# A change to a kernel

A Trainium2 kernel in raw Bass for eight cores. Each change is traced through the code before it is run; then its result is given, and at the end why.

## The inputs

From the reference program:

~~~python
kernel_name = 'mk_recurrent_d1_jaxref_1024_9c03bb'
def setup_inputs(seed: int = 0):
    np.random.seed(seed)
    _w = jnp.asarray
    def _L0_attn_setup():
        import jax, jax.numpy as jnp
        import numpy as np
        EMBED_DIM = 1024
        NUM_HEADS = 16
        HEAD_DIM = EMBED_DIM // NUM_HEADS
        BATCH = 2
        SEQ = 2048
        key = jax.random.key(seed)
        ks = jax.random.split(key, 9)
        f16 = jnp.float16
        def w(k):
            return (jax.random.normal(k, (EMBED_DIM, EMBED_DIM), dtype=jnp.float32) * 0.02).astype(f16)
        def b(k):
            return (jax.random.normal(k, (EMBED_DIM,), dtype=jnp.float32) * 0.02).astype(f16)
        hidden = (jax.random.normal(ks[0], (BATCH, SEQ, EMBED_DIM), dtype=jnp.float32) * 0.5).astype(f16)
        return {'hidden_states': hidden, 'wq': w(ks[1]), 'bq': b(ks[2]), 'wk': w(ks[3]), 'bk': b(ks[4]), 'wv': w(ks[5]), 'bv': b(ks[6]), 'wo': w(ks[7]), 'bo': b(ks[8])}
    _L0_attn_in = _L0_attn_setup()
    def _L0_ffn_setup():
        import jax, jax.numpy as jnp
        import numpy as np
        R = 64
        key = jax.random.key(seed)
        k1, k2, k3 = jax.random.split(key, 3)
        B, S, D_IN, D_OUT = (8, 4096, 1024, 1024)
        x = jax.random.normal(k1, (B, S, D_IN), dtype=jnp.float32)
        weight = jax.random.normal(k2, (D_OUT, D_IN), dtype=jnp.float32) * (1.0 / np.sqrt(D_IN))
        disha = jax.random.normal(k3, (R, D_OUT), dtype=jnp.float32) * 0.01
        return {'x': x, 'weight': weight, 'disha': disha}
    _L0_ffn_in = _L0_ffn_setup()
    _d = {
        "L0_attn_hidden_states": _L0_attn_in["hidden_states"],
        "L0_attn_wq": _L0_attn_in["wq"],
        "L0_attn_bq": _L0_attn_in["bq"],
        "L0_attn_wk": _L0_attn_in["wk"],
        "L0_attn_bk": _L0_attn_in["bk"],
        "L0_attn_wv": _L0_attn_in["wv"],
        "L0_attn_bv": _L0_attn_in["bv"],
        "L0_attn_wo": _L0_attn_in["wo"],
        "L0_attn_bo": _L0_attn_in["bo"],
        "L0_ffn_weight": _L0_ffn_in["weight"],
        "L0_ffn_disha": _L0_ffn_in["disha"],
    }
    _x0 = _d["L0_attn_hidden_states"]
    _d["L0_attn_hidden_states"] = jax.random.normal(jax.random.fold_in(jax.random.key(seed), 1), (8, 2048, 1024), dtype=_x0.dtype)
    del _x0
    return _d
~~~

## The kernel

This version passes the check below.

~~~python
import numpy as np
import concourse.bass as bass
import concourse.mybir as mybir
from concourse.bass_utils import run_bass_kernel_spmd
from contextlib import ExitStack
F32 = mybir.dt.float32
F16 = mybir.dt.float16
AF = mybir.ActivationFunctionType
ALU = mybir.AluOpType
T, E, H, D = 2048, 1024, 16, 64
NP = 128
NTT = T // NP
ECH = E // NP
NTC = 4
NPAIR = H // 2
MM_US = 0.2155
EXP_SET = "natural_log_exp_and_others"
def batches():
    out, u = [], 0
    for tc in range(NTC):
        for p in range(NPAIR):
            for sc in range(0, 4 * tc + 4, 2):
                out.append((tc, p, [(u + i, sc + i, max(0, sc + i - 4 * tc) * NP) for i in range(2)]))
                u += 2
    return out
def fillers(tc):
    n = 4 * tc
    K = [[("K", t, p), ("Q", t, p)] for t in (tc, tc + 1) for p in range(NPAIR)]
    v0, v1 = ([("V", tt, h) for tt in range(n, n + 4)] for h in range(2))
    if tc == 3:
        return (K[2] + K[3] + v1[:2] + K[4] + K[5] + K[6] + K[7] + v1[2:] +
                [("O", tt, h) for tt in range(12) for h in range(2)])
    if tc == 0:
        q = [K[1], K[2], K[3] + v1[:1], K[4] + v1[1:2], K[5] + v1[2:], K[6], K[7], K[8] + K[9]]
    else:
        q = [v0, K[2] + K[3][:1], K[3][1:] + v1[:1], K[4] + v1[1:2], K[5] + v1[2:], K[6], K[7], K[8] + K[9]]
    if tc == 2:
        for i in range(4):
            q[3 + i] = q[3 + i] + [("V", 12 + i, 0)]
    for i in range(4):
        q[i].insert(0, ("LN", n + 4 + i))
        q[i + 1].insert(0, ("T", n + 4 + i))
    for i in range(1, 4):
        q[i][:2] = [q[i][1], q[i][0]]
    for i in range(16):
        if i // 2 == 4 * tc + (i // 2) % 4:
            q[(4 if tc == 0 else 0) + i // 2 % 4].append(("WEFF", i))
    return sum(q, [])
QUOTA = [[23] * NPAIR, [25] * NPAIR, [29] * NPAIR, [56, 56, 26, 37, 37, 37, 36, 35]]
BEHIND = 6
AHEAD = 12
MARGIN = 0.15
GATES = {(1, 5): (0, 1, 2), (1, 7): (3, 4, 5), (2, 2): (6, 7, 8), (2, 7): (9, 10, 11), (3, 1): (12, 13, 14, 15)}
NEVER = float("inf")
def schedule():
    order, tiles = [], []
    bs = batches()
    def whole(kind, *which):
        n = len(tiles)
        tiles.append((kind,) + which)
        order.append(("T", n) + which if kind == "T" else ("MM", n, 0, ECH))
        order.append(("EV", n) + tiles[n])
        if kind == "Q":
            order.append(("WQK", 3))
    order += [("LNS", 0), ("LNR", 0), ("LNA", 0), ("LNS", 1), ("LNR", 1), ("LNS", 2), ("LNR", 2)]
    for tt in range(4):
        whole("T", tt)
        if tt < 3:
            order.append(("LNA", tt + 1))
        if tt == 0:
            order += [("LNS", 3), ("LNR", 3)]
        if tt > 0:
            whole("V", tt - 1, 0)
    whole("V", 3, 0)
    order += [("XL", 4), ("XL", 5), ("WL", 0), ("WL", 1)]
    whole("K", 0, 0)
    whole("Q", 0, 0)
    done = {("tile", len(tiles) - 1): 0.0, ("ev", len(tiles) - 2): 0.5, ("ev", len(tiles) - 1): 1.1,
            ("XL", 4): 4.0, ("XL", 5): 5.0, ("WL", 0): 8.0, ("WL", 1): 9.0, ("WQK", 1): 0.0, ("WQK", 2): 0.0,
            ("WQK", 3): 4.0}
    for n, x in enumerate(tiles):
        done[x] = 0.0 if x[0] != "Q" else 1.1
    for tt in range(4):
        done["LNA", tt] = done["LNS", tt] = done["T-", tt] = 0.0
    free = {"PE": 0.0, "ACT": 0.0, "DVE": 0.0, "POOL": 0.0}
    clock = [0.0]
    def there(what, after=0.0):
        return done.get(what, NEVER) + after <= clock[0]
    def take(engine, us, what, *token):
        free[engine] = clock[0] + us
        done[what] = clock[0] + us
        if token:
            order.append(token)
    unit_batch = {u: b for b, x in enumerate(bs) for u, _, _ in x[2]}
    unit_info = {u: (x[0], x[1], sc, off) for x in bs for u, sc, off in x[2]}
    units = len(unit_info)
    s_next, v_next, e_next, m_next = [0], [0], [0], [0]
    sums, evictions, rests, weff, norms, stores, reloads = [], [], [], [], [], [], []
    loads = []
    queue, cur, given, target = [], [None, 0], [0], [0.0]
    burst, silu = [], [None]
    left = {}
    gates_left = []
    residuals = [(tt, h) for tt in range(12, 16) for h in range(2)]
    last_residual = [0.0]
    masked = [u for u in range(units) if unit_info[u][2] >= 4 * unit_info[u][0]]
    def o_index(tt, h):
        return 2 * tt + h
    def fill_ready():
        n = len(tiles)
        if cur[0] is not None:
            return True
        if not there(("ev", n - 2), 0.3):
            return False
        src = burst if burst and burst[0] == "now" else None
        if src:
            return len(src) > 1 and there(("WEFF", 15), 0.3)
        while queue and queue[0][0] in ("LN", "WEFF"):
            w = queue.pop(0)
            (norms if w[0] == "LN" else weff).append(w[1])
        for j in range(min(3, len(queue))):
            w = queue[j]
            if w[0] in ("LN", "WEFF"):
                break
            ok = (there(("LNA", w[1]), 0.2) if w[0] == "T" else
                  there(("T", w[1]), 0.2) if w[0] == "V" else
                  there(("T", 4 * w[1] + 3), 0.2) and there(("WQK", 8 * w[1] + w[2])) if w[0] in "KQ" else
                  there(("NRM", w[1] // 4 * 8 + 7), 0.3) and there(("WO",)))
            if ok:
                if j and w[0] != "O":
                    queue.insert(0, queue.pop(j))
                    return True
                if not j:
                    return True
        return False
    def fill():
        if cur[0] is None:
            now_burst = burst and burst[0] == "now"
            w = burst.pop(1) if now_burst else queue.pop(0)
            cur[0], cur[1] = len(tiles), 0
            tiles.append(w)
            if w[0] == "T":
                take("PE", 0.62, ("tile", cur[0]), "T", cur[0], w[1])
                done["T-", w[1]] = done["tile", cur[0]]
                evictions.append(cur[0])
                given[0] += 2
                cur[0] = None
                return
        n, a = cur
        take("PE", MM_US, ("mm",), "MM", n, a, a + 1)
        cur[1] = a + 1
        if tiles[n][0] != "G":
            given[0] += 1
        if cur[1] == ECH:
            done["tile", n] = free["PE"]
            evictions.append(n)
            cur[0] = None
            w = tiles[n]
            if w[0] == "Q" and 8 * w[1] + w[2] + 3 < 32:
                order.append(("WQK", 8 * w[1] + w[2] + 3))
                done["WQK", 8 * w[1] + w[2] + 3] = clock[0] + 4.5
            if burst and burst[0] == "now" and len(burst) == 1:
                burst.clear()
            elif burst and burst[0] == "soon" and (w[0] != "G"):
                burst[1] -= 1
    def tensor():
        if burst and burst[0] == "soon" and cur[0] is None and burst[1] <= 0 and not any(
                w == ("V", 14, 1) and burst[2][0] == 12 for w in queue):
            burst[:] = ["now"] + [("G", tt, h) for tt in burst[2] for h in range(2)]
        if burst:
            if fill_ready():
                fill()
            return
        b = s_next[0]
        ready = False
        if b < len(bs):
            tc, p, us = bs[b]
            ready = there(("K", tc, p), 0.3) and there(("Q", tc, p), 0.3) and b - v_next[0] < 3
            if b:
                u = us[0][0]
                ready = ready and there(("E", u - 2), 0.15) and there(("E", u - 1), MARGIN - (512 - us[0][2]) / 2400)
        late = given[0] < target[0] - BEHIND and (queue or cur[0] is not None)
        can = fill_ready()
        if ready and not (late and can):
            tc, p, us = bs[b]
            t = clock[0] + 0.1
            for u, sc, off in us:
                t += (512 - off) / 2400
                done["S", u] = t
            take("PE", t + 0.1 - clock[0], ("S-", b), "S", b)
            s_next[0] += 1
            mine = [x for x in bs if x[:2] == (tc, p)]
            act = [sum(0.22 + 2 * (512 - off) * 0.83e-3 for _, _, off in x[2]) for x in mine]
            target[0] += QUOTA[tc][p] * act[us[0][1] // 2] / sum(act)
            if tc == 3 and p == 0 and us[0][1] == 0:
                order.extend([("XR", 0), ("XR", 1)])
                done["XR", 0] = done["XR", 1] = clock[0] + 4.0
            if us[0][1] == 0:
                queue.extend(left.pop(tc, []))
            return
        b = v_next[0]
        if b < min(s_next[0], len(bs) - 2):
            tc, p, us = bs[b]
            ok = True
            for u, sc, off in us:
                ok = ok and there(("mask", u) if sc >= 4 * tc else ("E", u), 0.2) and there(("V", sc, p // 4), 0.3)
            if us[0][1] == 0 and b:
                ok = ok and there(("NRM", 8 * tc + p - 1), 0.3)
            if ok:
                take("PE", sum(2 * (512 - off) for _, _, off in us) / 2400, ("PV", b), "PV", b)
                v_next[0] += 1
                if us[1][1] == 4 * tc + 3:
                    sums.append(8 * tc + p)
                    done["sums", 8 * tc + p] = free["PE"]
                    if (tc, p) in GATES:
                        burst[:] = ["soon", 1 + (cur[0] is not None), GATES[tc, p]]
                        gates_left[:] = [("G", tt, h) for tt in GATES[tc, p] for h in range(2)]
                return
        if can and given[0] < target[0] + AHEAD:
            fill()
    def scalar():
        if silu[0] == "on":
            if evictions and tiles[evictions[0]][0] == "G" and there(("tile", evictions[0]), 0.2):
                n = evictions.pop(0)
                take("ACT", 0.62, ("ev", n), "EV", n, *tiles[n])
                done[tiles[n]] = free["ACT"]
                gates_left.remove(tiles[n])
                if not gates_left:
                    take("ACT", 0.62 + 1.35, ("exp",), "EXP")
                    silu[0] = None
                    if tiles[n][1] == 15:
                        order.append(("WO",))
                        done["WO",] = clock[0] + 11.0
            return
        for tt in norms[:1]:
            if there(("LNS", tt), 0.1) and ("LNR", tt) not in done:
                take("ACT", 0.6, ("LNR", tt), "LNR", tt)
                return
        u = e_next[0]
        if u < units and there(("S", u), 0.15) and (u < 6 or there(("PV", unit_batch[u - 6]), 0.1)):
            take("ACT", 0.22 + 2 * (512 - unit_info[u][3]) * 0.83e-3, ("E", u), "E", unit_batch[u], u % 2)
            e_next[0] += 1
            return
        if burst and gates_left and e_next[0] == 2 * s_next[0]:
            take("ACT", 1.35, ("silu",), "SILU")
            silu[0] = "on"
    def vector():
        if evictions and tiles[evictions[0]][0] != "G" and there(("tile", evictions[0]), 0.27):
            n = evictions[0]
            w = tiles[n]
            ok = True
            if w[0] == "O":
                m = o_index(w[1], w[2])
                ok = m < 4 or there(("ST", m - 4))
            if w[:2] == ("Q", 2):
                ok = there(("WEFF", 15))
            if ok:
                evictions.pop(0)
                take("DVE", 0.77 if w[0] in "KQ" else 0.71, ("ev", n), "EV", n, *w)
                done[w] = free["DVE"]
                if w == ("Q", 3, 7):
                    order.append(("XF",))
                    done["XF",] = clock[0] + 8.0
                if w == ("V", NTT - 1, 1):
                    order.append(("BO",))
                if w[0] == "O":
                    rests.append((n, w[1], w[2]))
                return
        if sums and there(("sums", sums[0]), 0.27):
            k = sums[0]
            for us, piece in ((1.5, "NRA"), (1.2, "NRB"), (1.45, "NRM")):
                if (piece, k) not in done:
                    take("DVE", us, (piece, k), piece, k)
                    break
            if ("NRM", k) in done:
                sums.pop(0)
            return
        soon = min([done.get(("tile", n), NEVER) + 0.27 for n in evictions[:1]] +
                   [done.get(("sums", k), NEVER) + 0.27 for k in sums[:1]] + [NEVER])
        def room(us):
            return not clock[0] < soon < clock[0] + 0.6 * us
        if norms:
            tt = norms[0]
            if ("LNS", tt) not in done:
                if there(("XL", tt)) and there(("LNA", tt - 2)) and room(1.7):
                    take("DVE", 1.75, ("LNS", tt), "LNS", tt)
                    return
            elif there(("LNR", tt), 0.1) and there(("T-", tt - 1), 0.27) and room(0.65):
                take("DVE", 0.65, ("LNA", tt), "LNA", tt)
                norms.pop(0)
                if tt + 2 < NTT:
                    loads.append(tt + 2)
                return
        if rests:
            n, tt, h = rests[0]
            if there(("XR", tt)) and room(1.55):
                rests.pop(0)
                take("DVE", 1.6, ("OM", n), "OM", n, tt, h)
                stores.append((n, tt, h))
                return
        if weff and there(("WL", weff[0])) and room(0.68):
            i = weff.pop(0)
            take("DVE", 0.7, ("WEFF", i), "WEFF", i)
            if i + 2 < 2 * ECH:
                reloads.append(i + 2)
    def gpsimd():
        if m_next[0] < len(masked):
            u = masked[m_next[0]]
            if there(("E", u), 0.1):
                take("POOL", 0.72, ("mask", u))
                m_next[0] += 1
                return
        open_masks = m_next[0] < len(masked) and masked[m_next[0]] < 2 * s_next[0]
        if residuals and there(("XF",)) and there(("G", 15, 1), 0.1) and not open_masks:
            m = 8 - len(residuals)
            if clock[0] - last_residual[0] > 8.0 and (m < 2 or there(("O", 3, 1))) and (m < 6 or there(("O", 7, 1))):
                take("POOL", 3.0, ("XB", m), "XB", *residuals.pop(0))
                last_residual[0] = clock[0]
    def sync():
        for tt in [tt for tt in loads if there(("LNA", tt - 2), 0.1)]:
            loads.remove(tt)
            order.append(("XL", tt))
            done["XL", tt] = clock[0] + 3.5
        for i in [i for i in reloads if there(("WEFF", i - 2), 0.1)]:
            reloads.remove(i)
            order.append(("WL", i))
            done["WL", i] = clock[0] + 4.0
        for n, tt, h in [x for x in stores if there(("OM", x[0]), 0.1)]:
            stores.remove((n, tt, h))
            order.append(("ST", tt, h))
            done["ST", o_index(tt, h)] = clock[0] + 2.5
            if h == 1 and tt + 2 < 12:
                order.append(("XR", tt + 2))
                done["XR", tt + 2] = clock[0] + 3.5
    for tc in range(NTC):
        left[tc] = fillers(tc)
    while (s_next[0] < len(bs) or v_next[0] < len(bs) - 2 or e_next[0] < units or queue or cur[0] is not None or
           evictions or sums or rests or stores or residuals or m_next[0] < len(masked)):
        for engine, step in (("ACT", scalar), ("DVE", vector), ("POOL", gpsimd), ("PE", tensor)):
            if free[engine] <= clock[0]:
                step()
        sync()
        clock[0] += 0.02
        assert clock[0] < 2000, (s_next, v_next, e_next, queue[:3], cur, evictions, sums, burst, silu)
    last = [len(tiles) + i for i in range(8)]
    tiles += [("O", tt, h) for tt in range(12, 16) for h in range(2)]
    order.append(("PV", len(bs) - 2))
    for n in last[:2]:
        order.append(("MM", n, 0, ECH - 1))
    order += [("PV", len(bs) - 1)]
    for n in last[2:4]:
        order.append(("MM", n, 0, ECH - 1))
    order += [("NRA", 31), ("NRB", 31), ("NRM", 31)]
    for n in last[:4]:
        order.append(("MM", n, ECH - 1, ECH))
    for i, n in enumerate(last):
        if i >= 4:
            order.append(("MM", n, 0, ECH))
        order.append(("EV", n) + tiles[n])
        order.append(("ST",) + tiles[n][1:])
    schedule.us = clock[0]
    return order, tiles
def build_program():
    nc = bass.Bass("TRN2", target_bir_lowering=False)
    x_d = nc.dram_tensor("x", [T, E], F16, kind="ExternalInput").ap()
    wqk_d = nc.dram_tensor("wqk", [NPAIR, NP, 2 * ECH * NP], F16, kind="ExternalInput").ap()
    wv_d = nc.dram_tensor("wv", [2, NP, ECH, 512], F16, kind="ExternalInput").ap()
    wo_d = nc.dram_tensor("wo", [NP, ECH, E], F16, kind="ExternalInput").ap()
    wT_d = nc.dram_tensor("wT", [E, E], F32, kind="ExternalInput").ap()
    disha_d = nc.dram_tensor("disha", [64, E], F32, kind="ExternalInput").ap()
    bqk_d = nc.dram_tensor("bqk", [NP, 2 * ECH], F16, kind="ExternalInput").ap()
    bv_d = nc.dram_tensor("bv", [1, E], F16, kind="ExternalInput").ap()
    bo_d = nc.dram_tensor("bo", [1, E], F16, kind="ExternalInput").ap()
    tri_d = nc.dram_tensor("tri", [NP, NP], F16, kind="ExternalInput").ap()
    eye_d = nc.dram_tensor("eye", [NP, NP], F16, kind="ExternalInput").ap()
    out_d = nc.dram_tensor("out", [T, E], F32, kind="ExternalOutput").ap()
    base = (nc.sbuf_base + 31) // 32 * 32
    top = nc.sbuf_top
    used = 0
    def at(name, shape, dtype, off=None):
        nonlocal used
        per = int(np.prod(shape[1:])) * mybir.dt.size(dtype)
        if off is None:
            off = used
            used += (per + 31) // 32 * 32
        assert base + off + per <= top, (name, off, per, top - base)
        return nc.alloc_sbuf_tensor_at(name, shape, dtype, offset=base + off)
    KT = at("KT", [NP, ECH, T], F16)
    Vp = at("Vp", [NP, NTT, NPAIR, 192], F16)
    XG = at("XG", [NP, NTT + 1, ECH, NP], F16)
    o_QA = used
    QA = [at(f"QA{i}", [NP, ECH, 512], F16) for i in range(NTC - 1)]
    o_weff = used
    Weff = at("Weff", [NP, ECH, E], F16)
    o_wv = used
    wv = at("wv_sb", [NP, 2, ECH, 512], F16)
    wo = at("wo_sb", [NP, ECH, E], F16, o_weff)
    QA.append(at("QA3", [NP, ECH, 512], F16, o_wv))
    esb = [at(f"esb{i}", [NP, 512], F32, o_wv + 8192 + 2048 * i) for i in range(4)]
    o_wqk = used
    wqk = [at(f"wqk{i}", [NP, 2, ECH, NP], F16) for i in range(3)]
    o_PT = used
    PT = [at(f"PT{i}", [NP, 2, 512], F16) for i in range(6)]
    tS = at("tS", [NP, 512], F32)
    rS = at("rS", [NP, 16], F32)
    Rb = at("Rb", [NP, 512], F32)
    xin = [at(f"xin{i}", [NP, E], F16) for i in range(2)]
    xn = at("xn", [NP, E], F16)
    tri = at("tri_sb", [NP, NP], F16)
    eye = at("eye_sb", [NP, NP], F16)
    o_bvo = used
    bvb = at("bvb", [NP, E], F16)
    bob = at("bob", [NP, E], F16, o_bvo)
    st6 = [at(f"st6_{i}", [NP, 12], F32) for i in range(2)]
    mv = [at(f"mv_{i}", [NP, 2], F32) for i in range(2)]
    lnv = [at(f"lnv_{i}", [NP, 1], F32) for i in range(2)]
    rstd = [at(f"rstd_{i}", [NP, 1], F32) for i in range(2)]
    neg2 = at("neg2", [NP, 1], F32)
    epsc = at("epsc", [NP, 1], F32)
    bqk16 = at("bqk16", [NP, 2 * ECH], F16)
    bqk = at("bqk", [NP, 2 * ECH], F32)
    xfirst = [at(f"xfirst{i}", [NP, E], F16, o_PT + 2048 * i) for i in range(4)]
    wbuf = [at(f"wbuf{i}", [NP, 512], F32, o_QA + 2 * 8192 + 2048 * i) for i in range(2)]
    D2 = at("D2", [NP, E], F32, o_QA + 2 * 8192 + 4096)
    xlast = [at(f"xlast{i}", [NP, E], F16, o_wqk + 2048 * i) for i in range(4)]
    elast = [at(f"elast{i}", [NP, 512], F32, o_wqk + 8192 + 2048 * i if i < 2 else o_QA + 2048 * (i - 2))
             for i in range(8)]
    tlast = [at(f"tlast{i}", [NP, 512], F32, o_PT + 2048 * i) for i in range(6)]
    ORDER, TILES = schedule()
    BS = batches()
    UNITS = [(u, tc, p, sc, off) for tc, p, units in BS for u, sc, off in units]
    masks = list(np.cumsum([1 if sc >= 4 * tc else 0 for _, tc, _, sc, _ in UNITS]))
    nth, seen = [], {}
    for t in TILES:
        nth.append(seen.get(t[0], 0))
        seen[t[0]] = nth[-1] + 1
    o_nth = {t[1:]: nth[n] for n, t in enumerate(TILES) if t[0] == "O"}
    BY_DVE = [27, 31]
    BY_POOL = [24, 25, 26, 28, 29, 30]
    tile_no = {t: n for n, t in enumerate(TILES)}
    def bank_of(n):
        k = n - (len(TILES) - 8)
        if k < 0 or k >= 6:
            return n % 2
        return (n % 2) if k < 2 else 2 + (k - 2)
    with ExitStack() as ctx:
        e = ctx.enter_context
        PSS = e(nc.psum_tensor("PSS", [NP, 4, 512], F32))
        PSO = e(nc.psum_tensor("PSO", [NP, 2, 512], F32))
        PSF = e(nc.psum_tensor("PSF", [NP, 2, 512], F32))
        sem = lambda n: e(nc.semaphore(n))
        s_eye, s_tri, s_bqk16, s_bv, s_bo, s_d2 = (sem(n) for n in ("s_eye", "s_tri", "s_bqk16", "s_bv", "s_bo", "s_d2"))
        s_wv = [sem(f"s_wv{i}") for i in range(2)]
        s_wo = sem("s_wo")
        s_wqk = [sem(f"s_wqk{i}") for i in range(3)]
        s_wt = [sem(f"s_wt{i}") for i in range(2)]
        s_xf = [sem(f"s_xf{i}") for i in range(4)]
        s_x = [sem(f"s_x{i}") for i in range(2)]
        s_ones, s_cst, s_cst0, s_weff = sem("s_ones"), sem("s_cst"), sem("s_cst0"), sem("s_weff")
        s_st, s_mv, s_ln, s_rstd, s_xn = (sem(n) for n in ("s_st", "s_mv", "s_ln", "s_rstd", "s_xn"))
        s_xl = sem("s_xl")
        s_tile = sem("s_tile")
        s_ev = {k: sem(f"s_ev{k}") for k in "TVKQGO"}
        s_s, s_exp, s_mask, s_pv = sem("s_s"), sem("s_exp"), sem("s_mask"), sem("s_pv")
        s_turn, s_inv, s_rb, s_nrm = (sem(n) for n in ("s_turn", "s_inv", "s_rb", "s_nrm"))
        s_mul, s_add, s_addp, s_bog, s_xb = (sem(n) for n in ("s_mul", "s_add", "s_addp", "s_bog", "s_xb"))
        s_out = [sem(f"s_out{i}") for i in range(4)]
        s_outlast = sem("s_outlast")
        block = e(nc.Block())
        def ps(n):
            b = bank_of(n)
            return PSF[:, b, :] if b < 2 else PSS[:, b - 2, :]
        psT = [PSF.ap().bitcast(F16)[:, i, :] for i in range(2)]
        tri2 = bass.AP(tri.ap().tensor, tri.ap().offset, [list(tri.ap().ap[0]), [0, 2], [1, NP]])
        spread = bass.AP(rS.ap().tensor, rS.ap().offset, [list(rS.ap().ap[0]), [1, 16], [0, 32]])
        def out_buffer(m):
            return esb[m % 4] if m < 24 else elast[m - 24]
        def keys(tc, ec):
            return XG[:, 4 * tc + 1:4 * tc + 5, ec, :]
        @block.sync
        def sync_program(sp):
            sp.dma_start(out=xfirst[0][:], in_=x_d[0:NP, :]).then_inc(s_xf[0], 16)
            sp.dma_start(out=eye[:], in_=eye_d).then_inc(s_eye, 16)
            for tt in range(1, 3):
                sp.dma_start(out=xfirst[tt][:], in_=x_d[tt * NP:(tt + 1) * NP, :]).then_inc(s_xf[tt], 16)
            sp.dma_start(out=wv[:, 0], in_=wv_d[0]).then_inc(s_wv[0], 16)
            sp.dma_start(out=xfirst[3][:], in_=x_d[3 * NP:4 * NP, :]).then_inc(s_xf[3], 16)
            sp.dma_start(out=bvb[:], in_=bv_d.to_broadcast([NP, E])).then_inc(s_bv, 16)
            sp.dma_start(out=bqk16[:], in_=bqk_d).then_inc(s_bqk16, 16)
            sp.dma_start(out=tri[:], in_=tri_d).then_inc(s_tri, 16)
            for c in range(3):
                sp.dma_start(out=wqk[c][:], in_=wqk_d[c].rearrange(
                    "p (a e o) -> p a e o", a=2, e=ECH)).then_inc(s_wqk[c], 16)
                if c == 1:
                    sp.dma_start(out=wv[:, 1], in_=wv_d[1]).then_inc(s_wv[1], 16)
            for t in ORDER:
                if t[0] == "WQK":
                    c = t[1]
                    sp.wait_ge(s_tile, tile_no["Q", (c - 3) // 8, (c - 3) % 8] + 1)
                    sp.dma_start(out=wqk[c % 3][:], in_=wqk_d[c % 8].rearrange(
                        "p (a e o) -> p a e o", a=2, e=ECH)).then_inc(s_wqk[c % 3], 16)
                elif t[0] == "XL" and t[1] >= 4:
                    tt = t[1]
                    if tt >= 6:
                        sp.wait_ge(s_xn, tt - 1)
                    sp.dma_start(out=xin[tt % 2][:], in_=x_d[tt * NP:(tt + 1) * NP, :]).then_inc(s_x[tt % 2], 16)
                elif t[0] == "WL":
                    i, ec, h = t[1], t[1] // 2, t[1] % 2
                    if i == 0:
                        sp.dma_start(out=D2[0:64, :], in_=disha_d).then_inc(s_d2, 16)
                        sp.dma_start(out=D2[64:128, :], in_=disha_d).then_inc(s_d2, 16)
                    if i >= 2:
                        sp.wait_ge(s_weff, i - 1)
                    sp.dma_start(out=wbuf[h][:], in_=wT_d[ec * NP:(ec + 1) * NP, h * 512:(h + 1) * 512]).then_inc(
                        s_wt[h], 16)
                elif t[0] == "BO":
                    sp.wait_ge(s_ev["V"], 2 * NTT)
                    sp.dma_start(out=bob[:], in_=bo_d.to_broadcast([NP, E])).then_inc(s_bo, 16)
                elif t[0] == "WO":
                    sp.wait_ge(s_tile, tile_no["G", NTT - 1, 1] + 1)
                    sp.dma_start(out=wo[:], in_=wo_d).then_inc(s_wo, 16)
                elif t[0] == "XR":
                    tt = t[1]
                    if tt < 2:
                        sp.wait_ge(s_xn, 15 + tt)
                    else:
                        sp.wait_ge(s_add, 2 * tt - 2)
                    sp.dma_start(out=xin[tt % 2][:], in_=x_d[tt * NP:(tt + 1) * NP, :]).then_inc(s_x[tt % 2], 16)
                elif t[0] == "XF":
                    sp.wait_ge(s_tile, tile_no["Q", 3, 7] + 1)
                    for i in range(4):
                        sp.dma_start(out=xlast[i][:], in_=x_d[(12 + i) * NP:(13 + i) * NP, :]).then_inc(s_xl, 16)
                elif t[0] == "ST":
                    _, tt, h = t
                    m = o_nth[tt, h]
                    if m < 24:
                        sp.wait_ge(s_add, m + 1)
                    elif m in BY_DVE:
                        sp.wait_ge(s_add, 24 + BY_DVE.index(m) + 1)
                    else:
                        sp.wait_ge(s_addp, BY_POOL.index(m) + 1)
                    sp.dma_start(out=out_d[tt * NP:(tt + 1) * NP, h * 512:(h + 1) * 512],
                                 in_=out_buffer(m)[:]).then_inc(s_out[m % 4] if m < 24 else s_outlast, 16)
            for i in range(4):
                sp.wait_ge(s_out[i], 16 * len(range(i, 24, 4)))
            sp.wait_ge(s_outlast, 16 * 8)
        @block.tensor
        def tensor_program(pe):
            pe.wait_ge(s_eye, 16)
            def bank_free(n):
                if n >= 2 and bank_of(n) < 2:
                    before = n - 2 if n < len(TILES) - 2 else n - 6
                    pe.wait_ge(s_ev[TILES[before][0]], nth[before] + 1)
            for t in ORDER:
                if t[0] == "T":
                    _, n, tt = t
                    pe.wait_ge(s_xn, tt + 1)
                    bank_free(n)
                    for j in range(ECH):
                        ins = pe.transpose(psT[n % 2][:, j * NP:(j + 1) * NP], xn[:, j * NP:(j + 1) * NP], eye[:])
                    ins.then_inc(s_tile, 1)
                elif t[0] == "MM":
                    _, n, a, b = t
                    kind, i, j = TILES[n]
                    if a == 0:
                        bank_free(n)
                        if kind == "V":
                            pe.wait_ge(s_ev["T"], i + 1)
                            pe.wait_ge(s_wv[j], 16)
                        elif kind in "KQ":
                            pe.wait_ge(s_ev["T"], 4 * i + 4)
                            pe.wait_ge(s_wqk[(8 * i + j) % 3], 16 * ((8 * i + j) // 3 + 1))
                        elif kind == "G":
                            pe.wait_ge(s_weff, 2 * ECH)
                        else:
                            pe.wait_ge(s_nrm, 2 * (8 * (i // 4) + 8 - (b < ECH)))
                            pe.wait_ge(s_wo, 16)
                            if bank_of(n) >= 2:
                                pe.wait_ge(s_exp, len(UNITS))
                    elif kind == "O" and i >= 12:
                        pe.wait_ge(s_nrm, 64)
                    for ec in range(a, b):
                        if kind == "V":
                            l, r = XG[:, i + 1, ec, :], wv[:, j, ec, :]
                        elif kind == "K":
                            l, r = wqk[(8 * i + j) % 3][:, 0, ec, :], keys(i, ec)
                        elif kind == "Q":
                            l, r = wqk[(8 * i + j) % 3][:, 1, ec, :], keys(i, ec)
                        elif kind == "G":
                            l, r = XG[:, i + 1, ec, :], Weff[:, ec, j * 512:(j + 1) * 512]
                        else:
                            l, r = QA[i // 4][:, ec, i % 4 * NP:(i % 4 + 1) * NP], wo[:, ec, j * 512:(j + 1) * 512]
                        ins = pe.matmul(ps(n), l, r, start=ec == 0, stop=ec == ECH - 1)
                    if b == ECH:
                        ins.then_inc(s_tile, 1)
                elif t[0] == "S":
                    tc, p, units = BS[t[1]]
                    if units[0][1] == 0:
                        pe.wait_ge(s_ev["K"], 8 * tc + p + 1)
                        pe.wait_ge(s_ev["Q"], 8 * tc + p + 1)
                    for i, (u, sc, off) in enumerate(units):
                        if u >= 2:
                            pe.wait_ge(s_exp, u - 1)
                        for h in range(2):
                            ins = pe.matmul(PSS[:, 2 * i + h, off:512],
                                            KT[64 * h:64 * h + 64, p, sc * NP:(sc + 1) * NP],
                                            QA[tc][64 * h:64 * h + 64, p, off:512], start=True, stop=True)
                        ins.then_inc(s_s, 1)
                elif t[0] == "PV":
                    tc, p, units = BS[t[1]]
                    for u, sc, off in units:
                        if sc >= 4 * tc:
                            pe.wait_ge(s_mask, int(masks[u]))
                        else:
                            pe.wait_ge(s_exp, u + 1)
                        pe.wait_ge(s_ev["V"], nth[tile_no["V", sc, p // 4]] + 1)
                        if u == 0:
                            pe.wait_ge(s_ones, 1)
                        first, last = sc == 0, sc == 4 * tc + 3
                        if sc == 0 and u > 0:
                            pe.wait_ge(s_nrm, 2 * (8 * tc + p) - 1)
                        pe.matmul(PSO[:, 0, off:512], Vp[:, sc, p, 0:128], PT[u % 6][:, 0, off:512],
                                  start=first, stop=last)
                        if sc == 0 and u > 0:
                            pe.wait_ge(s_nrm, 2 * (8 * tc + p))
                        pe.matmul(PSO[:, 1, off:512], Vp[:, sc, p, 64:192], PT[u % 6][:, 1, off:512],
                                  start=first, stop=last).then_inc(s_pv, 1)
        @block.vector
        def vector_program(dve):
            for t in ORDER:
                if t[0] == "LNS":
                    tt = t[1]
                    if tt < 4:
                        x = xfirst[tt]
                        dve.wait_ge(s_xf[tt], 16)
                    else:
                        x = xin[tt % 2]
                        dve.wait_ge(s_x[tt % 2], 16 * (tt // 2 - 1))
                    if tt >= 2:
                        dve.wait_ge(s_mv, tt - 1)
                    dve.bn_stats(st6[tt % 2][:, 0:6], x[:, 0:512]).then_inc(s_st, 1)
                    dve.bn_stats(st6[tt % 2][:, 6:12], x[:, 512:1024]).then_inc(s_st, 1)
                    dve.wait_ge(s_st, 2 * tt + 2)
                    if tt >= 2:
                        dve.wait_ge(s_xn, tt - 1)
                    dve.bn_aggr(mv[tt % 2][:], st6[tt % 2][:]).then_inc(s_mv, 1)
                elif t[0] == "LNA":
                    tt = t[1]
                    dve.wait_ge(s_rstd, tt + 1)
                    if tt >= 1:
                        dve.wait_ge(s_tile, tile_no["T", tt - 1] + 1)
                    x = xfirst[tt] if tt < 4 else xin[tt % 2]
                    dve.tensor_scalar(xn[:], x[:], mv[tt % 2][:, 0:1], rstd[tt % 2][:],
                                      ALU.subtract, ALU.mult).then_inc(s_xn, 1)
                elif t[0] == "WEFF":
                    ec, h = t[1] // 2, t[1] % 2
                    c = slice(h * 512, (h + 1) * 512)
                    if t[1] == 0:
                        dve.wait_ge(s_d2, 32)
                    dve.wait_ge(s_wt[h], 16 * (ec + 1))
                    dve.tensor_add(Weff[:, ec, c], wbuf[h][:], D2[:, c]).then_inc(s_weff, 1)
                elif t[0] == "EV" and t[2] == "T" and t[3] >= 4:
                    _, n, _, tt = t
                    dve.wait_ge(s_tile, n + 1)
                    dve.tensor_copy(XG[:, tt + 1, :, :].rearrange("p a b -> p (a b)"), psT[n % 2]).then_inc(s_ev["T"], 1)
                elif t[0] == "EV" and t[2] == "V":
                    _, n, _, tt, h = t
                    if tt + h == 0:
                        dve.wait_ge(s_bv, 16)
                    dve.wait_ge(s_tile, n + 1)
                    v = Vp[:, tt, 4 * h:4 * h + 4, :]
                    v = bass.AP(v.tensor, v.offset, [list(v.ap[0]), [192, 4], [128, 2], [1, 64]])
                    dve.tensor_tensor(v, ps(n).rearrange("p (a b c) -> p a b c", a=4, b=2),
                                      bvb[:, h * 512:(h + 1) * 512].rearrange("p (a b c) -> p a b c", a=4, b=2),
                                      ALU.add).then_inc(s_ev["V"], 1)
                elif t[0] == "EV" and t[2] in "KQ":
                    _, n, kind, tc, p = t
                    if kind == "K" and tc + p == 0:
                        dve.wait_ge(s_bqk16, 16)
                        dve.tensor_copy(bqk[:], bqk16[:]).then_inc(s_cst, 1)
                        dve.wait_ge(s_cst, 1)
                    dve.wait_ge(s_tile, n + 1)
                    if kind == "K":
                        dve.tensor_scalar(KT[:, p, tc * 512:(tc + 1) * 512], ps(n), bqk[:, p:p + 1], None,
                                          ALU.add).then_inc(s_ev["K"], 1)
                    else:
                        if tc == 2 and p == 0:
                            dve.wait_ge(s_weff, 2 * ECH)
                        dve.tensor_scalar(QA[tc][:, p, :], ps(n), bqk[:, 8 + p:9 + p], None,
                                          ALU.add).then_inc(s_ev["Q"], 1)
                elif t[0] == "EV" and t[2] == "O":
                    _, n, _, tt, h = t
                    m = nth[n]
                    c = slice(h * 512, (h + 1) * 512)
                    g = XG[:, tt, 4 * h:4 * h + 4, :].rearrange("p a b -> p (a b)")
                    dve.wait_ge(s_tile, n + 1)
                    dve.wait_ge(s_ev["G"], 2 * tt + h + 1)
                    if m < 24:
                        if m == 0:
                            dve.wait_ge(s_bo, 16)
                        if m >= 4:
                            dve.wait_ge(s_out[m % 4], 16 * (m // 4))
                        dve.tensor_tensor(esb[m % 4][:], ps(n), bob[:, c], ALU.add).then_inc(s_ev["O"], 1)
                    else:
                        if m == 30:
                            dve.wait_ge(s_addp, 2)
                        t_m = tlast[(m - 24) % 6]
                        dve.tensor_tensor(t_m[:], ps(n), g, ALU.mult).then_inc(s_ev["O"], 1)
                        if m in BY_DVE:
                            dve.wait_ge(s_ev["O"], m + 1)
                            dve.wait_ge(s_xb, m - 23)
                            dve.tensor_tensor(out_buffer(m)[:], out_buffer(m)[:], t_m[:], ALU.add).then_inc(s_add, 1)
                elif t[0] == "OM":
                    _, n, tt, h = t
                    m = nth[n]
                    c = slice(h * 512, (h + 1) * 512)
                    g = XG[:, tt, 4 * h:4 * h + 4, :].rearrange("p a b -> p (a b)")
                    dve.wait_ge(s_ev["O"], m + 1)
                    dve.tensor_tensor(esb[m % 4][:], esb[m % 4][:], g, ALU.mult).then_inc(s_mul, 1)
                    dve.wait_ge(s_mul, m + 1)
                    dve.wait_ge(s_x[tt % 2], 16 * (6 + tt // 2 + 1))
                    dve.tensor_tensor(esb[m % 4][:], esb[m % 4][:], xin[tt % 2][:, c], ALU.add).then_inc(s_add, 1)
                elif t[0] == "NRA":
                    k = t[1]
                    tc, p = k // 8, k % 8
                    dve.wait_ge(s_pv, sum(8 * (4 * c + 4) for c in range(tc)) + (p + 1) * (4 * tc + 4))
                    dve.transpose(tS[0:64, :], PSO[64:128, 0, :])
                    dve.transpose(tS[64:128, :], PSO[0:64, 1, :]).then_inc(s_turn, 1)
                elif t[0] == "NRB":
                    k = t[1]
                    dve.wait_ge(s_turn, k + 1)
                    dve.reciprocal(rS[:], tS[:].rearrange("p (a b) -> p a b", b=32)[:, :, 0]).then_inc(s_inv, 1)
                    dve.wait_ge(s_inv, k + 1)
                    dve.transpose(Rb[:], spread).then_inc(s_rb, 1)
                elif t[0] == "NRM":
                    k = t[1]
                    tc, p = k // 8, k % 8
                    dve.wait_ge(s_rb, k + 1)
                    dve.tensor_tensor(QA[tc][0:64, p, :], PSO[0:64, 0, :], Rb[0:64, :],
                                      ALU.mult).then_inc(s_nrm, 1)
                    dve.tensor_tensor(QA[tc][64:128, p, :], PSO[64:128, 1, :], Rb[64:128, :],
                                      ALU.mult).then_inc(s_nrm, 1)
        @block.scalar
        def scalar_program(act):
            act.preload_act_table_set(EXP_SET)
            act.wait_ge(s_cst0, 1)
            for t in ORDER:
                if t[0] == "LNR":
                    tt = t[1]
                    act.wait_ge(s_mv, tt + 1)
                    if tt >= 2:
                        act.wait_ge(s_xn, tt - 1)
                    act.activation(lnv[tt % 2][:], mv[tt % 2][:, 1:2], AF.Ln, bias=epsc[:]).then_inc(s_ln, 1)
                    act.wait_ge(s_ln, tt + 1)
                    act.activation(rstd[tt % 2][:], lnv[tt % 2][:], AF.Exp, scale=-0.5).then_inc(s_rstd, 1)
                elif t[0] == "SILU":
                    act.preload_act_table(AF.Silu)
                elif t[0] == "EXP":
                    act.preload_act_table_set(EXP_SET)
                elif t[0] == "EV" and t[2] == "G":
                    _, n, _, tt, h = t
                    act.wait_ge(s_tile, n + 1)
                    g = XG[:, tt, 4 * h:4 * h + 4, :].rearrange("p a b -> p (a b)")
                    act.activation(g, ps(n), AF.Silu).then_inc(s_ev["G"], 1)
                elif t[0] == "EV" and t[2] == "T" and t[3] < 4:
                    _, n, _, tt = t
                    act.wait_ge(s_tile, n + 1)
                    act.activation(XG[:, tt + 1, :, :].rearrange("p a b -> p (a b)"), psT[n % 2],
                                   AF.Copy).then_inc(s_ev["T"], 1)
                elif t[0] == "E":
                    tc, p, units = BS[t[1]]
                    u, sc, off = units[t[2]]
                    act.wait_ge(s_s, u + 1)
                    if u >= 6:
                        act.wait_ge(s_pv, u - 5)
                    act.activation(PT[u % 6][:, :, off:512], PSS[:, 2 * t[2]:2 * t[2] + 2, off:512],
                                   AF.Exp, bias=neg2[:], scale=0.125).then_inc(s_exp, 1)
        @block.gpsimd
        def gpsimd_program(pool):
            pool.memset(neg2[:], -2.0)
            pool.memset(epsc[:], 1e-5).then_inc(s_cst0, 1)
            pool.wait_ge(s_xn, 4)
            pool.memset(Vp[:, :, :, 64:128].rearrange("p t q c -> p (t q) c"), 1.0).then_inc(s_ones, 1)
            pool.wait_ge(s_tri, 16)
            for t in ORDER:
                if t[0] == "S":
                    tc, p, units = BS[t[1]]
                    for u, sc, off in units:
                        if sc >= 4 * tc:
                            pool.wait_ge(s_exp, u + 1)
                            a = PT[u % 6][:, :, off:off + NP]
                            pool.tensor_tensor(a, a, tri2, ALU.mult).then_inc(s_mask, 1)
                elif t[0] == "XB":
                    _, tt, h = t
                    m = o_nth[tt, h]
                    c = slice(h * 512, (h + 1) * 512)
                    if m == 24:
                        pool.wait_ge(s_bo, 16)
                        pool.wait_ge(s_xl, 64)
                    if m == 26 or m == 30:
                        pool.wait_ge(s_tile, tile_no["O", 3 if m == 26 else 7, 1] + 1)
                    pool.wait_ge(s_ev["G"], 2 * tt + h + 1)
                    g = XG[:, tt, 4 * h:4 * h + 4, :].rearrange("p a b -> p (a b)")
                    pool.tensor_tensor(out_buffer(m)[:], bob[:, c], g, ALU.mult).then_inc(s_bog, 1)
                    pool.wait_ge(s_bog, m - 23)
                    pool.tensor_tensor(out_buffer(m)[:], out_buffer(m)[:], xlast[tt - 12][:, c],
                                       ALU.add).then_inc(s_xb, 1)
                elif t[0] == "EV" and t[2] == "O":
                    _, n, _, tt, h = t
                    m = nth[n]
                    if m in BY_POOL:
                        pool.wait_ge(s_ev["O"], m + 1)
                        pool.tensor_tensor(out_buffer(m)[:], out_buffer(m)[:], tlast[(m - 24) % 6][:],
                                           ALU.add).then_inc(s_addp, 1)
    return nc
def make_inputs(inputs):
    f16 = np.float16
    x = np.asarray(inputs["L0_attn_hidden_states"])
    wq = np.asarray(inputs["L0_attn_wq"])
    wk = np.asarray(inputs["L0_attn_wk"])
    wv = np.asarray(inputs["L0_attn_wv"])
    wo = np.asarray(inputs["L0_attn_wo"])
    bq = np.asarray(inputs["L0_attn_bq"])
    bk = np.asarray(inputs["L0_attn_bk"])
    bv = np.asarray(inputs["L0_attn_bv"])
    bo = np.asarray(inputs["L0_attn_bo"])
    w = np.asarray(inputs["L0_ffn_weight"])
    disha = np.asarray(inputs["L0_ffn_disha"])
    def by_pair(a):
        return a.reshape(NPAIR, NP, ECH, NP).transpose(0, 3, 2, 1)
    def by_row(a):
        return np.ascontiguousarray(a.reshape(E, ECH, NP).transpose(2, 1, 0))
    common = dict(
        wqk=np.ascontiguousarray(np.stack([by_pair(wk), by_pair(wq)], axis=2)).reshape(NPAIR, NP, 2 * ECH * NP),
        wv=np.ascontiguousarray(by_row(wv).reshape(NP, ECH, 2, 512).transpose(2, 0, 1, 3)), wo=by_row(wo),
        wT=np.ascontiguousarray(w.T.astype(np.float32)),
        disha=np.ascontiguousarray(disha.astype(np.float32)),
        bqk=np.ascontiguousarray(np.concatenate([bk.reshape(ECH, NP).T, bq.reshape(ECH, NP).T], axis=1)),
        bv=np.ascontiguousarray(bv.reshape(1, E)),
        bo=np.ascontiguousarray(bo.reshape(1, E)),
        tri=np.triu(np.ones((NP, NP), dtype=f16)),
        eye=np.eye(NP, dtype=f16),
    )
    return [dict(x=np.ascontiguousarray(x[b]), **common) for b in range(8)]
def kernel(**inputs):
    in_maps = make_inputs(inputs)
    nc = build_program()
    res = run_bass_kernel_spmd(nc, in_maps, core_ids=list(range(8)))
    return np.stack([res.results[b]["out"] for b in range(8)], axis=0)
~~~

## The check

Each version is built for the chip and then run in the instruction-level simulator with its race detector on. The run must end, and the outputs must be finite and agree with the reference within bounds. A version can fail by a data race, a semaphore race, a deadlock, NaN or inf, wrong values, a read of memory that it has not written, or a refusal by the build. The simulator fills memory that was never written with NaN and refuses most reads of bytes that still belong to an earlier tile. The race detector takes semaphore waits and drains, with what follows from them, as order. Queue order serves between TensorE's matmuls and transposes, except in the row-tile case below; on another engine it does not order a compute instruction's write after an earlier compute instruction's read, whatever the distance. It also counts as data races, when nothing orders them, two engines on one PSUM bank and 32-partition quadrant, reads included; two matmuls from different row tiles of one tiling mode into one bank and quadrant; and two Pool instructions in which different Q7 cores both read or both write the same 16 partitions, the cores being counted from each operand's start partition. A wait on an engine's compute instruction covers its earlier compute instructions. Most reads of SBUF or PSUM bytes last written under another tensor's name are refused, padding included.

## Change 1, to the kernel above

~~~diff
--- before.py
+++ after.py
@@ -46,10 +46,11 @@
         if i // 2 == 4 * tc + (i // 2) % 4:
             q[(4 if tc == 0 else 0) + i // 2 % 4].append(("WEFF", i))
     return sum(q, [])
+TURNED = (1, 2, 3)
 QUOTA = [[23] * NPAIR, [25] * NPAIR, [29] * NPAIR, [56, 56, 26, 37, 37, 37, 36, 35]]
 BEHIND = 6
 AHEAD = 12
-MARGIN = 0.15
+MARGIN = -0.2
 GATES = {(1, 5): (0, 1, 2), (1, 7): (3, 4, 5), (2, 2): (6, 7, 8), (2, 7): (9, 10, 11), (3, 1): (12, 13, 14, 15)}
 NEVER = float("inf")
 def schedule():
@@ -178,14 +179,14 @@
             ready = there(("K", tc, p), 0.3) and there(("Q", tc, p), 0.3) and b - v_next[0] < 3
             if b:
                 u = us[0][0]
-                ready = ready and there(("E", u - 2), 0.15) and there(("E", u - 1), MARGIN - (512 - us[0][2]) / 2400)
+                ready = ready and there(("E", u - 2), 0.15) and there(("E", u - 1), 0.05 + MARGIN - (512 - us[0][2]) / 2400)
         late = given[0] < target[0] - BEHIND and (queue or cur[0] is not None)
         can = fill_ready()
         if ready and not (late and can):
             tc, p, us = bs[b]
             t = clock[0] + 0.1
             for u, sc, off in us:
-                t += (512 - off) / 2400
+                t = max(t, done.get(("E", u - 2), 0.0) + 0.15) + (512 - off) / 2400
                 done["S", u] = t
             take("PE", t + 0.1 - clock[0], ("S-", b), "S", b)
             s_next[0] += 1
@@ -232,6 +233,10 @@
                         order.append(("WO",))
                         done["WO",] = clock[0] + 11.0
             return
+        for k in sums[:1]:
+            if k // 8 not in TURNED and ("LNK", k) not in done and there(("sums", k), 0.15):
+                take("ACT", 1.9, ("LNK", k), "LNK", k)
+                return
         for tt in norms[:1]:
             if there(("LNS", tt), 0.1) and ("LNR", tt) not in done:
                 take("ACT", 0.6, ("LNR", tt), "LNR", tt)
@@ -241,7 +246,7 @@
             take("ACT", 0.22 + 2 * (512 - unit_info[u][3]) * 0.83e-3, ("E", u), "E", unit_batch[u], u % 2)
             e_next[0] += 1
             return
-        if burst and gates_left and e_next[0] == 2 * s_next[0]:
+        if burst and gates_left and all(("LNK", k) in done or k // 8 in TURNED for k in sums) and e_next[0] == 2 * s_next[0]:
             take("ACT", 1.35, ("silu",), "SILU")
             silu[0] = "on"
     def vector():
@@ -268,15 +273,17 @@
                 return
         if sums and there(("sums", sums[0]), 0.27):
             k = sums[0]
-            for us, piece in ((1.5, "NRA"), (1.2, "NRB"), (1.45, "NRM")):
+            for us, piece in ((1.5, "NRA"), (1.2, "NRB")) * (k // 8 in TURNED) + ((1.45, "NRM"),):
                 if (piece, k) not in done:
-                    take("DVE", us, (piece, k), piece, k)
+                    if piece != "NRM" or k // 8 in TURNED or there(("LNK", k), 0.1):
+                        take("DVE", us, (piece, k), piece, k)
                     break
             if ("NRM", k) in done:
                 sums.pop(0)
-            return
+            if free["DVE"] > clock[0]:
+                return
         soon = min([done.get(("tile", n), NEVER) + 0.27 for n in evictions[:1]] +
-                   [done.get(("sums", k), NEVER) + 0.27 for k in sums[:1]] + [NEVER])
+                   [done.get(("sums" if k // 8 in TURNED else "LNK", k), NEVER) + 0.27 for k in sums[:1]] + [NEVER])
         def room(us):
             return not clock[0] < soon < clock[0] + 0.6 * us
         if norms:
@@ -358,7 +365,6 @@
             order.append(("MM", n, 0, ECH))
         order.append(("EV", n) + tiles[n])
         order.append(("ST",) + tiles[n][1:])
-    schedule.us = clock[0]
     return order, tiles
 def build_program():
     nc = bass.Bass("TRN2", target_bir_lowering=False)
@@ -462,7 +468,8 @@
         s_tile = sem("s_tile")
         s_ev = {k: sem(f"s_ev{k}") for k in "TVKQGO"}
         s_s, s_exp, s_mask, s_pv = sem("s_s"), sem("s_exp"), sem("s_mask"), sem("s_pv")
-        s_turn, s_inv, s_rb, s_nrm = (sem(n) for n in ("s_turn", "s_inv", "s_rb", "s_nrm"))
+        s_turn, s_inv, s_rb, s_nrm, s_lnl, s_lnk = (
+            sem(n) for n in ("s_turn", "s_inv", "s_rb", "s_nrm", "s_lnl", "s_lnk"))
         s_mul, s_add, s_addp, s_bog, s_xb = (sem(n) for n in ("s_mul", "s_add", "s_addp", "s_bog", "s_xb"))
         s_out = [sem(f"s_out{i}") for i in range(4)]
         s_outlast = sem("s_outlast")
@@ -473,6 +480,9 @@
         psT = [PSF.ap().bitcast(F16)[:, i, :] for i in range(2)]
         tri2 = bass.AP(tri.ap().tensor, tri.ap().offset, [list(tri.ap().ap[0]), [0, 2], [1, NP]])
         spread = bass.AP(rS.ap().tensor, rS.ap().offset, [list(rS.ap().ap[0]), [1, 16], [0, 32]])
+        Rs = [tS, Rb]
+        def turned(k):
+            return k + 1 - 8
         def out_buffer(m):
             return esb[m % 4] if m < 24 else elast[m - 24]
         def keys(tc, ec):
@@ -728,17 +738,22 @@
                     dve.transpose(tS[64:128, :], PSO[0:64, 1, :]).then_inc(s_turn, 1)
                 elif t[0] == "NRB":
                     k = t[1]
-                    dve.wait_ge(s_turn, k + 1)
+                    dve.wait_ge(s_turn, turned(k))
                     dve.reciprocal(rS[:], tS[:].rearrange("p (a b) -> p a b", b=32)[:, :, 0]).then_inc(s_inv, 1)
-                    dve.wait_ge(s_inv, k + 1)
+                    dve.wait_ge(s_inv, turned(k))
                     dve.transpose(Rb[:], spread).then_inc(s_rb, 1)
                 elif t[0] == "NRM":
                     k = t[1]
                     tc, p = k // 8, k % 8
-                    dve.wait_ge(s_rb, k + 1)
-                    dve.tensor_tensor(QA[tc][0:64, p, :], PSO[0:64, 0, :], Rb[0:64, :],
+                    if tc in TURNED:
+                        R = Rb
+                        dve.wait_ge(s_rb, turned(k))
+                    else:
+                        R = Rs[k % 2]
+                        dve.wait_ge(s_lnk, k + 1)
+                    dve.tensor_tensor(QA[tc][0:64, p, :], PSO[0:64, 0, :], R[0:64, :],
                                       ALU.mult).then_inc(s_nrm, 1)
-                    dve.tensor_tensor(QA[tc][64:128, p, :], PSO[64:128, 1, :], Rb[64:128, :],
+                    dve.tensor_tensor(QA[tc][64:128, p, :], PSO[64:128, 1, :], R[64:128, :],
                                       ALU.mult).then_inc(s_nrm, 1)
         @block.scalar
         def scalar_program(act):
@@ -775,6 +790,17 @@
                         act.wait_ge(s_pv, u - 5)
                     act.activation(PT[u % 6][:, :, off:512], PSS[:, 2 * t[2]:2 * t[2] + 2, off:512],
                                    AF.Exp, bias=neg2[:], scale=0.125).then_inc(s_exp, 1)
+                elif t[0] == "LNK":
+                    k = t[1]
+                    p = k % 8
+                    act.wait_ge(s_pv, (p + 1) * 4)
+                    if k >= 2:
+                        act.wait_ge(s_nrm, 2 * (k - 1))
+                    R = Rs[k % 2]
+                    act.activation(R[0:64, :], PSO[64:128, 0, :], AF.Ln)
+                    act.activation(R[64:128, :], PSO[0:64, 1, :], AF.Ln).then_inc(s_lnl, 1)
+                    act.wait_ge(s_lnl, k + 1)
+                    act.activation(R[:], R[:], AF.Exp, scale=-1.0).then_inc(s_lnk, 1)
         @block.gpsimd
         def gpsimd_program(pool):
             pool.memset(neg2[:], -2.0)
~~~

### Trace

1. Hunks in order.
- `TURNED = (1, 2, 3)` added; `MARGIN` goes from 0.15 to -0.2.
- `tensor()`: the E(u-1) gate gains 0.05, and the estimated S finish takes E(u-2) into account.
- `scalar()`: emits `("LNK", k)` for k in 0..7; SILU also waits for outstanding LNKs.
- `vector()`: NRA and NRB only for k >= 8, NRM(0..7) after LNK; the return happens only if DVE was taken; `soon` uses the LNK key.
- `schedule.us` removed.
- Semaphores `s_lnl`, `s_lnk` added; `Rs = [tS, Rb]`; `turned(k) = k - 7`.
- NRB and NRM waits renumbered; NRM picks R.
- ACT gets the LNK branch: two Ln reads of PSO, then Exp in place.

2. Do the renumbered counts meet their increments? `s_turn` rises once per NRA, and NRA is now emitted only for k = 8..31. At k=8 `turned` is 1, at k=20 it is 13, at k=31 it is 24; the increments before those waits are 1, 13 and 24. `s_inv` and `s_rb` follow the same count. The hand-appended tail `("NRA", 31), ("NRB", 31), ("NRM", 31)` is in tc 3, which is turned. `s_nrm` still gets two per k from k=0, so the PE waits `2 * (8 * tc + p)` and the O waits up to 64 keep their meaning.

3. Is each token emitted exactly once for k < 8? In `vector()` the tuple times False is empty, leaving `(1.45, "NRM")`. It is taken only if `there(("LNK", k), 0.1)`; then NRM is in `done` and k is popped in the same call. `scalar()` guards with `("LNK", k) not in done` on `sums[0]`. So the order is LNK(k), NRM(k), LNK(k+1). For k=8 the first piece not done is NRA, as before.

4. Does LNK wait for the right PVs? Pair p of tc 0 has sc = 0..3, four units, each with one `s_pv` increment. k=0 waits 4, k=4 waits 20, k=7 waits 32. All complete the pair.

5. Are the values right? `Vp[..., 0:128]` is head-0 values then ones, so PSO[64:128, 0] holds the sum in every row. `Vp[..., 64:192]` is ones then head 1, so PSO[0:64, 1] holds the sum. Ln puts them into R[0:64] and R[64:128]; Exp with scale -1 gives the reciprocal. NRM multiplies PSO[0:64, 0] by R[0:64] and PSO[64:128, 1] by R[64:128]. Heads match. Sums are positive, since each column includes at least its diagonal term. The error is that of two table evaluations, far below fp16 output rounding concerns.

6. Are both functions in the active table? `EXP_SET` holds exp and ln, as the Trainium skill's ScalarE page says. SILU first comes with `GATES` (1, 5), after S of tc 1; the first PV of each pair needs the previous pair's NRM, so LNK 0..7 precede (1,5)'s entry. No Ln runs under the Silu set.

7. Are the ACT operands legal? ScalarE reads PSUM fp32 and writes SBUF fp32, 64 partitions, with starts 64 to 0 and 0 to 64. The Trainium skill does not say that a ScalarE output must start where its input does. N is 512, one bank per read. Default bias is already used by `AF.Exp, scale=-0.5`. The builder's handling of that default for a 64-partition input is not printed; a small doubt remains.

8. Ordering on ACT: Exp reads what both Lns wrote. `act.wait_ge(s_lnl, k + 1)` follows the second Ln's increment, and a wait on an engine's instruction covers the earlier Ln. In-place Exp is elementwise.

9. Reuse of R: LNK(k) writes Rs[k%2], last read by NRM(k-2). k=2 waits `s_nrm` >= 2, which NRM(0) reaches; k=7 waits 12, which NRM(5) reaches. NRM(k-2) itself waited `s_lnk` k-1, so the older Exp is ordered too. k=0 and 1 have no predecessor. tS and Rb lie outside the xfirst/tlast overlays, which end at o_PT + 12288, exactly where tS starts.

10. The hand-over at k=8: NRA(8) writes tS, which NRM(6) read on the same DVE, and DVE queue order does not order that write. NRA(8) waits `s_pv` >= 32 + 8 = 40. PE's first unit of (1,0) waited `s_nrm` >= 15 and then 16 before its increment, so `s_pv` 40 implies NRM(7) finished. NRB(8) writing Rb, read by NRM(7), is covered by the same chain. Removing the tc 0 use of `s_rb` removes no order needed here.

11. PSUM banks: ACT now reads PSO banks 0 and 1. Against PE: PV of pair k+1 into bank 0 waits `s_nrm` >= 2(k+1)-1, NRM(k) waited `s_lnk` k+1, and that lies after both Lns. Bank 1 waits 2(k+1). Against DVE: NRM(k-1) finished before the PVs that LNK(k) waits for. So the three engines take turns.

12. Can PE run S early over scores being read? `MARGIN` lowers only the model's gate; `there` still needs E(u-1) to be in `done`, so its token is already in ORDER. The emitted code keeps `pe.wait_ge(s_exp, u - 1)` per unit, which covers PSS banks 2i and 2i+1. The changed `t` is only an estimate.

13. Deadlock: every emitted wait is on a token already in ORDER. LNK(k) needs PV tokens placed earlier. Pool masks are placed at S, wait for E tokens placed later, but those E need only S and PV(u-6), whose masks come earlier. No cycle with LNK arises, since PV of pair k needs only E tokens before LNK(k). When DVE no longer returns while LNK is pending, it runs LNS, LNA or WEFF whose own inputs are checked; `NEVER` in `soon` makes `room` true.

14. Does the changed timing break a hazard guarded only by the schedule? Gates overwrite XG blocks 12..15 at (3,1), which K/Q(3,7) read. The burst waits until `("V", 14, 1)` leaves the queue, placed after K[7]; the window of three could let V(14,1) overtake K(3,7) if its weights were late. Weights 31 load when Q(3,4) ends plus 4.5; K5, Q5, K6, Q6 take 32 matmuls, 6.9 us, so K(3,7) is ready first. Earlier gates overwrite blocks whose V, K, Q must already be consumed: gate 5 writes block 5 (tile 4), needed by V(4,1), which PV(1,4) onward required. Gates 9..11 after (2,7) overwrite tiles 8..10, needed by then-complete work. These hold whatever the timing.

15. Other overlays: QA2 over wbuf has `dve.wait_ge(s_weff, 2 * ECH)`; xlast and elast wait on `s_tile` counts; xin reloads wait on `s_xn` or `s_add`. Tile banks still need `s_ev` two tiles back, except for the last six tiles. `schedule.us` has no reader.

16. Weighing: no fault found. The riskiest new access is the reuse of tS and Rb across ACT and DVE, with the switch at k=8 closed by `pe.wait_ge(s_nrm, 2 * (8 * tc + p))` behind NRA's `s_pv` wait. The residual risk is an unseen builder rule for the shifted ACT operands or a schedule-dependent hazard. The forecast is a pass.

Verdict before the run: it passes the check (chance of passing: 88 in 100).

### Result

The version passed the check. It also gave the right result on a Trainium2 chip.

## Why change 1 passed

A near version deadlocked:

~~~text
DeadlockException: Deadlock detected!
simulate(): machine quiescent with 5 timeline(s) still parked — deadlock:
  Core 0: DVE waits for an instruction of its own.
  Core 0: DVE is stuck at I-4668 (EventSemaphore, just before kernel.py:745): s_rb (Sem143) is 0 and must be >= 1. DVE I-4813 (StreamTranspose, kernel.py:740) would add 1, but comes 145 instructions after this wait, on the same engine; 23 more instructions would add to it.
[cut]
~~~

From that version to this one:

~~~diff
--- before.py
+++ after.py
@@ -469,5 +469,6 @@
         s_ev = {k: sem(f"s_ev{k}") for k in "TVKQGO"}
         s_s, s_exp, s_mask, s_pv = sem("s_s"), sem("s_exp"), sem("s_mask"), sem("s_pv")
-        s_turn, s_inv, s_rb, s_nrm = (sem(n) for n in ("s_turn", "s_inv", "s_rb", "s_nrm"))
+        s_turn, s_inv, s_rb, s_nrm, s_lnl, s_lnk = (
+            sem(n) for n in ("s_turn", "s_inv", "s_rb", "s_nrm", "s_lnl", "s_lnk"))
         s_mul, s_add, s_addp, s_bog, s_xb = (sem(n) for n in ("s_mul", "s_add", "s_addp", "s_bog", "s_xb"))
         s_out = [sem(f"s_out{i}") for i in range(4)]
@@ -480,4 +481,7 @@
         tri2 = bass.AP(tri.ap().tensor, tri.ap().offset, [list(tri.ap().ap[0]), [0, 2], [1, NP]])
         spread = bass.AP(rS.ap().tensor, rS.ap().offset, [list(rS.ap().ap[0]), [1, 16], [0, 32]])
+        Rs = [tS, Rb]
+        def turned(k):
+            return k + 1 - 8
         def out_buffer(m):
             return esb[m % 4] if m < 24 else elast[m - 24]
@@ -735,15 +739,20 @@
                 elif t[0] == "NRB":
                     k = t[1]
-                    dve.wait_ge(s_turn, k + 1)
+                    dve.wait_ge(s_turn, turned(k))
                     dve.reciprocal(rS[:], tS[:].rearrange("p (a b) -> p a b", b=32)[:, :, 0]).then_inc(s_inv, 1)
-                    dve.wait_ge(s_inv, k + 1)
+                    dve.wait_ge(s_inv, turned(k))
                     dve.transpose(Rb[:], spread).then_inc(s_rb, 1)
                 elif t[0] == "NRM":
                     k = t[1]
                     tc, p = k // 8, k % 8
-                    dve.wait_ge(s_rb, k + 1)
-                    dve.tensor_tensor(QA[tc][0:64, p, :], PSO[0:64, 0, :], Rb[0:64, :],
+                    if tc in TURNED:
+                        R = Rb
+                        dve.wait_ge(s_rb, turned(k))
+                    else:
+                        R = Rs[k % 2]
+                        dve.wait_ge(s_lnk, k + 1)
+                    dve.tensor_tensor(QA[tc][0:64, p, :], PSO[0:64, 0, :], R[0:64, :],
                                       ALU.mult).then_inc(s_nrm, 1)
-                    dve.tensor_tensor(QA[tc][64:128, p, :], PSO[64:128, 1, :], Rb[64:128, :],
+                    dve.tensor_tensor(QA[tc][64:128, p, :], PSO[64:128, 1, :], R[64:128, :],
                                       ALU.mult).then_inc(s_nrm, 1)
         @block.scalar
@@ -782,4 +791,15 @@
                     act.activation(PT[u % 6][:, :, off:512], PSS[:, 2 * t[2]:2 * t[2] + 2, off:512],
                                    AF.Exp, bias=neg2[:], scale=0.125).then_inc(s_exp, 1)
+                elif t[0] == "LNK":
+                    k = t[1]
+                    p = k % 8
+                    act.wait_ge(s_pv, (p + 1) * 4)
+                    if k >= 2:
+                        act.wait_ge(s_nrm, 2 * (k - 1))
+                    R = Rs[k % 2]
+                    act.activation(R[0:64, :], PSO[64:128, 0, :], AF.Ln)
+                    act.activation(R[64:128, :], PSO[0:64, 1, :], AF.Ln).then_inc(s_lnl, 1)
+                    act.wait_ge(s_lnl, k + 1)
+                    act.activation(R[:], R[:], AF.Exp, scale=-1.0).then_inc(s_lnk, 1)
         @block.gpsimd
         def gpsimd_program(pool):
~~~

The easiest break is between the schedule and the emitters. For k = 0..7, `k // 8 not in TURNED`, so ORDER carries `LNK` and `NRM` but no `NRA` or `NRB`.

The near version lacks the emitter lines. Its `NRM` waits `s_rb` at `k + 1` for every k, and it has no `LNK` branch in `scalar_program`. The message shows this: DVE waits for `s_rb` >= 1 at value 0. The only increments come from `dve.transpose(Rb[:], spread)`, one at I-4813 and 23 more, which makes 24, one for each k = 8..31. All stand behind the wait on DVE's own queue, so it can never be met.

Here the first tc takes `dve.wait_ge(s_lnk, k + 1)`, which ACT's Exp raises. The turned ones take `turned(k)`, 1 at k = 8 and 24 at k = 31, matching one increment each of `s_turn`, `s_inv` and `s_rb`. The old `k + 1` would ask 9 at k = 8 where one increment exists (not run alone).

Buffer reuse also holds. `LNK` waits `2 * (k - 1)` on `s_nrm`. NRA(8) waits `s_pv` >= 40, which PE reaches only past `s_nrm` >= 16. The deciding rule, that a wait needs reachable increments, comes from the code and the message.

The trace in hindsight. The forecast was right. Steps 2 and 3 decided it: the counts 1, 13 and 24, and no `NRB` for k < 8. Steps 9 and 10 close the buffer reuse.

Step 13 is false in "every emitted wait is on a token already in ORDER": the Pool mask stands at the `S` token and waits for an `E` token placed later, as the same step then says.

Step 14 is false in "XG blocks 12..15 at (3,1), which K/Q(3,7) read": `keys(3, ec)` reads blocks 13..16, so only 13..15 overlap.

Step 7 left open the partition-shifted ACT operands and the default bias on 64 partitions. The pass and the right result on the chip settle both for these instructions.

To carry over. When a change gives some iterations another path, recount every semaphore whose increments those iterations used to make, and check that each remaining wait, including the skipped iterations' own consumer, names a count the new path reaches.
